# A change to a kernel

A Trainium2 kernel in raw Bass. Each change is traced through the code before it is run; then its result is given, and at the end why.

## The inputs

From the reference program:

~~~python
kernel_name = 'mk_gnn_resnorm_d1_gnn_r8_fce729'
_drawn_inputs = setup_inputs
def setup_inputs(seed: int=0):
    np.random.seed(seed)
    _w = jnp.asarray
    def _rec_inputs():
        import jax
        import jax.numpy as jnp
        _gk = jax.random.key(seed)
        x = -8.776e-05 + 1 * jax.random.normal(jax.random.fold_in(_gk, 1), (6250, 512), jnp.float32)
        _s = jax.random.randint(jax.random.fold_in(_gk, 2), (50000,), 0, 6250, jnp.int32)
        _d = jax.random.randint(jax.random.fold_in(_gk, 3), (50000,), 0, 6250, jnp.int32)
        _loop = jnp.arange(6250, dtype=jnp.int32)
        src = jnp.concatenate([_s, _d, _loop])
        dst = jnp.concatenate([_d, _s, _loop])
        _o = jnp.argsort(dst, stable=True)
        src = src[_o]
        dst = dst[_o]
        return (x, src, dst)
    x, src, dst = _rec_inputs()
    def _L0_gnn_setup():
        import jax, jax.numpy as jnp
        import numpy as np
        N_NODES = 1250
        N_EDGES = 20000
        D_IN = 512
        D_HID = 512
        D_OUT = 512
        def _gcn_norm(edge_index, n_nodes):
            loop = jnp.arange(n_nodes, dtype=edge_index.dtype)
            src = jnp.concatenate([edge_index[0], loop])
            dst = jnp.concatenate([edge_index[1], loop])
            deg = jax.ops.segment_sum(jnp.ones_like(dst, dtype=jnp.float32), dst, num_segments=n_nodes)
            dinv = jnp.where(deg > 0, jax.lax.rsqrt(jnp.maximum(deg, 1.0)), 0.0)
            norm = dinv[src] * dinv[dst]
            return (src, dst, norm)
        def _gcn_conv(x, W, b, src, dst, norm, n_nodes):
            xw = x @ W
            msg = xw[src] * norm[:, None]
            out = jax.ops.segment_sum(msg, dst, num_segments=n_nodes)
            return out + b
        key = jax.random.key(seed)
        ks = jax.random.split(key, 8)
        x = jax.random.normal(ks[0], (N_NODES, D_IN), dtype=jnp.float32)
        edge_index = jax.random.randint(ks[1], (2, N_EDGES), 0, N_NODES, dtype=jnp.int64)
        def glorot(k, fan_in, fan_out):
            s = jnp.sqrt(6.0 / (fan_in + fan_out))
            return jax.random.uniform(k, (fan_in, fan_out), dtype=jnp.float32, minval=-s, maxval=s)
        W1 = glorot(ks[2], D_IN, D_HID)
        W2 = glorot(ks[3], D_HID, D_OUT)
        W3 = glorot(ks[4], D_OUT, D_OUT)
        b1 = jnp.zeros((D_HID,), jnp.float32)
        b2 = jnp.zeros((D_OUT,), jnp.float32)
        b3 = jnp.zeros((D_OUT,), jnp.float32)
        return {'x': x, 'edge_index': edge_index, 'W1': W1, 'b1': b1, 'W2': W2, 'b2': b2, 'W3': W3, 'b3': b3}
    _L0_gnn_all = _L0_gnn_setup()
    _L0_gnn_in = {k: v for k, v in _L0_gnn_all.items() if k in ('W1', 'b1', 'W2', 'b2', 'W3', 'b3')}
    del _L0_gnn_all
    return {'x': x, 'src': src, 'dst': dst, 'L0_gnn_W1': _L0_gnn_in['W1'], 'L0_gnn_b1': _L0_gnn_in['b1'], 'L0_gnn_W2': _L0_gnn_in['W2'], 'L0_gnn_b2': _L0_gnn_in['b2'], 'L0_gnn_W3': _L0_gnn_in['W3'], 'L0_gnn_b3': _L0_gnn_in['b3']}
def setup_inputs(seed=0):
    import zlib
    import numpy as np
    out = dict(_drawn_inputs(seed))
    spreads = {'L0_gnn_b1': (0.0, 0.1), 'L0_gnn_b2': (0.0, 0.1), 'L0_gnn_b3': (0.0, 0.1)}
    factors = {}
    for name, (base, spread) in spreads.items():
        noise = np.random.default_rng([zlib.crc32(name.encode()), seed]).standard_normal(out[name].shape)
        drawn = base * np.exp(spread * noise) if base else spread * noise
        out[name] = jnp.asarray(drawn.astype(out[name].dtype))
    for name, factor in factors.items():
        out[name] = (out[name] * factor).astype(out[name].dtype)
    return out
~~~

## The kernel

This version passes the check below. Parts that the changes do not touch are left out, as marked.

~~~python
from contextlib import ExitStack
import concourse.bass as bass
from concourse import mybir
F32 = mybir.dt.float32
I32 = mybir.dt.int32
F32R = mybir.dt.float32r
BF16 = mybir.dt.bfloat16
U8 = mybir.dt.uint8
ALU = mybir.AluOpType
ACT = mybir.ActivationFunctionType
AX = mybir.AxisListType
P = 128
EPS = 1e-5
LAYERS = 3
# ... lines 15 to 19 left out
CPG = CPW * CPQ
RING_QUADS = 5
STORE_QUADS = 7
DENSE = 17
# ... lines 24 to 31 left out
BLOCK = 4
# ... lines 33 to 45 left out
def gcn_three_layers_resnorm(nc, x, src, dst, W1, b1, W2, b2, W3, b3, out):
    N, D = x.shape
# ... lines 48 to 50 left out
    LAST = N - (TILES - 1) * P
    LIST_STEPS = -(-E // (P * CPS))
# ... lines 53 to 58 left out
    TAIL_ROWS = FULL_ROWS - FULL_BLOCKS * P
    TAIL_EDGES = E - FULL_ROWS * P
    X_BATCH = 4
    LAST_WHOLE = LAST - LAST % 16
    LAST_PARTS = [(0, LAST_WHOLE), (LAST_WHOLE, LAST - LAST_WHOLE)]
# ... lines 64 to 69 stand in the diff
    CPB = GPB * LPG
    MIDS = 2 * P // LOW
    EDGES = E - N
    USED = -(-EDGES // P)
    GROUPS = -(-USED // CPG)
# ... lines 75 to 77 left out
    DENSE_GROUPS, EARLY_GROUPS = dense_groups(DENSE), dense_groups(EARLY_DENSE)
# ... lines 79 to 84 left out
    GROUP = [(layer, own) for layer in range(LAYERS) for own in range(FIRST[layer], GROUPS)]
# ... lines 86 to 88 left out
    GROUP_AT = [sum(layer < l for layer, own in GROUP) for l in range(LAYERS + 1)]
    QUAD_AT = [sum(GROUP[g][0] < l for g, a in QUAD) for l in range(LAYERS + 1)]
    QUADS_TO = [sum(h <= g for h, a in QUAD) for g in range(ALL_GROUPS)]
    LAYER_QUADS = [QUAD_AT[l + 1] - QUAD_AT[l] for l in range(LAYERS)]
    DENSE_QUADS = LAYER_QUADS[1]
    BLOCKS = (TILES - 1) // BLOCK + 1
    UNITS = BLOCKS * DENSE
    WINDOWS = DENSE * P // WINDOW
# ... lines 97 to 111 left out
    UNITS_TO = [0, DENSE_QUADS - 6, DENSE_QUADS - 24]
    LAST_TO = DENSE_QUADS - 3
    RING = STORE_QUADS * CPQ
    LOOP_TILES = TILES - 2
# ... lines 116 to 121 left out
    def unit_quads(layer):
        last = DENSE if layer == LAYERS - 1 else 0
        inner = UNITS - DENSE - last
        return ([-1] * DENSE + [UNITS_FROM + (UNITS_TO[layer] - UNITS_FROM) * k // inner for k in range(inner)]
                + [UNITS_TO[layer] + (LAST_TO - UNITS_TO[layer]) * k // DENSE for k in range(last)])
    UNIT_QUAD = [unit_quads(layer) for layer in range(LAYERS)]
    def load_quads(quads):
        at = [-1] * (BLOCK + 1)
        for b in range(2, BLOCKS):
            free = max(0, quads[(b - 1) * DENSE - 1] + 1)
            at += [free + (quads[b * DENSE] - 3 - free) * k // BLOCK for k in range(BLOCK)]
        return at
# ... lines 134 to 152 left out
    def finish_quads(layer):
        if layer > 0:
            sparse = [(first_quad(layer, LAST_GROUP[t] + 1), 0, t) for t in range(DENSE, LOOP_TILES)]
            return sorted(sparse + [(UNIT_QUAD[layer][UNITS - DENSE + t] + 1, 1, t) for t in range(DENSE)])
        ready = sorted([(first_quad(0, LAST_GROUP[t] + 1) + 2, 0, t) for t in range(EARLY_DENSE, LOOP_TILES)]
                       + [(UNIT0_QUAD[UNITS0 - EARLY_DENSE + t] + 3, 1, t) for t in range(EARLY_DENSE)])
        found, at = [], -2
        for q, late, t in ready:
            at = max(q, at + 2)
            found.append((at, late, t))
        return sorted(found)
    FINISH = [finish_quads(layer) for layer in range(LAYERS)]
    TURN_OF = [{t: k for k, (q, late, t) in enumerate(finish)} for finish in FINISH]
    def finished_at(layer, q):
        return [t for at, late, t in FINISH[layer] if at == q]
# ... lines 168 to 198 left out
    assert all(sorted(t for q, late, t in finish) == list(range(LOOP_TILES)) for finish in FINISH)
    assert all(LAST_GROUP[t] + 1 < GROUPS for t in range(LOOP_TILES)) and window_quad(WINDOWS - 1) < LAYER_QUADS[0] - 1
    assert all(q < LAYER_QUADS[layer] for layer in range(LAYERS) for q, late, t in FINISH[layer]) and EARLY[0] >= DENSE
    assert all(abs(a[0] - b[0]) > 1 for a, b in zip(FINISH[0], FINISH[0][1:])) and len(pair_of(0)) == PAIR and Y0_SLOTS == 2 * PAIR
# ... lines 203 to 208 left out
    y_dram = [nc.dram_tensor(f"y{l}_dram", [TILES * P, D], F32, kind="Internal").ap() for l in range(LAYERS)]
    with ExitStack() as ctx:
        def sb(name, shape, dt):
            return ctx.enter_context(nc.sbuf_tensor(name, shape, dt))
        def sem(name):
            return ctx.enter_context(nc.semaphore(name))
        acc = sb("acc", [P, (TILES + 1) * D], F32)
        kept = sb("kept", [P, 2, COLS], I32)
        src_idx = kept[:, 0, :]
        lo_f = kept[:, 1, :].bitcast(F32)
        idx_stage = sb("idx_stage", [P, CPS], I32)
        mask = sb("mask", [P, 2, GROUPS], F32)
        own_slot = sb("own_slot", [P, 1], F32)
        group_tile = sb("group_tile", [1, GROUPS], I32)
        mask0 = sb("mask0", [P, 2, BOUNDARY], F32)
        first_tiles = sb("first_tiles", [1, BOUNDARY], F32)
        h_sb = sb("h_sb", [P, D], F32)
        ident = sb("ident", [P, P], F32)
        ones = sb("ones", [P, P], F32)
        place_iota = sb("place_iota", [P, P], F32)
        tile_iota = sb("tile_iota", [P, TILES], F32)
        own_place = sb("own_place", [P, 1], F32)
        own_share = sb("own_share", [P, 1], F32)
        own_next = sb("own_next", [P, 1], F32)
        own_room = sb("own_room", [P, 1], F32)
        line_at = sb("line_at", [P, LINE_BLOCKS, PAIRS], F32)
        near_at = sb("near_at", [P, SHARE // NEAR], F32)
        share = sb("share", [P, 4], F32)
        line_idx = sb("line_idx", [P, LINE_BLOCKS, PAIRS], I32)
        tile_first = sb("tile_first", [P, TILES], F32)
        broken = sb("broken", [P, 13], F32)
        unordered = sb("unordered", [1, 1], I32)
# ... lines 241 to 247 stand in the diff
            row_sb = first("row_sb", [P, D], F32)
            y0_words = first("y0_words", [P, 4, D], F32)
            onehot = first("onehot", [P, STORE_QUADS, CPQ, P], F32)
            ring = first("ring", [P, RING, D], F32)
            w2_sb = first("w2_sb", [P, FB, D], F32)
            w123 = first("w123", [P, FB, D], F32)
            bias = first("bias", [P, LAYERS, D], F32)
        y_words = 2 * D
        wide0 = sb("wide0", [P, WIDE0_SLOTS, PAIR * P], F32R)
        y0_rows = sb("y0_rows", [P, 4, D], F32R)
        sb("below_dense", [P, STORE_QUADS * CPQ * P - y_words], F32)
        dense_last = sb("dense_last", [P, y_words], F32R)
        sb("ring_rows", [P, RING_QUADS * CPQ, D], F32)
        dense_first = sb("dense_first", [P, (RING - RING_QUADS * CPQ) * D], F32R)
        x_rows = sb("x_rows", [P, D], F32R)
        wide_a = sb("wide_a", [P, WIDE_SLOTS, D], F32R)
        dense_next = sb("dense_next", [P, 3 * y_words], F32R)
        above_dense = sb("above_dense", [P, D], F32R)
        assert RING - RING_QUADS * CPQ == 2 * (YSLOTS - 4) and WIDE_SLOTS == FB - 1
# ... lines 267 to 272 stand in the diff
        any_onehot = onehot[:, 0:QUADS, :, :].rearrange("p q c n -> p (q c) n")
        tmp = ring[:, 0:CPS, :].rearrange("p c d -> p (c d)")
        cut = [0]
        def carve(words):
# ... lines 277 to 299 left out
        counts_turned = h_sb[0:LIST_GROUPS, 0:2 * P]
        tile_hot = h_sb[0:LIST_GROUPS, 2 * P:2 * P + 2 * TILES].rearrange("g (k t) -> g k t", k=2)
        tile_col = h_sb[0:LIST_GROUPS, 2 * P + 2 * TILES:2 * P + 2 * TILES + 3]
# ... lines 303 to 358 left out
        y0_raw = [y0_words[:, 1, :], y0_words[:, 3, :], w2_sb[:, 2, :], w2_sb[:, 3, :]]
        a0_slots = [src_idx[:, CHUNKS:CHUNKS + PAIR * P // 4].bitcast(U8)]
        assert CHUNKS + PAIR * P // 4 <= COLS
        free_rows = y_rows[(TILES * (LAYERS - 1) - 1 - BLOCK) % YSLOTS]
        last_x = [free_rows[:, 0, :], bias[:, 2, :]]
        last_row = [row_sb, free_rows[:, 1, :]]
# ... lines 365 to 379 left out
        count_iota = row_sb[:, 0:WIDTH]
# ... lines 381 to 396 left out
        ps = ctx.enter_context(nc.psum_tensor("ps", [P, 8, 512], F32))
        ORDER_BANK, TURN_BANK, PRODUCT_BANK, DEG_BANK = 4, 4, 5, 7
        LAST_TURN_BANKS, LAST_PRODUCT_BANK = (4, 6), 2
        LIST_BANK, OWNER_BANK, HIGH_BANK = 2, 7, 0
        X_BANK, BIAS_BANK, IOTA_BANK = 4, 5, 7
# ... lines 402 to 410 left out
        x_spread = sem("x_spread")
# ... lines 412 to 469 left out
        y_ready = sem("y_ready")
        y_stored = sem("y_stored")
        y_early = sem("y_early")
        x_loaded = sem("x_loaded")
# ... lines 474 to 479 stand in the diff
        win_masks = sem("win_masks")
        win_summed = sem("win_summed")
        win_found = sem("win_found")
        win_loaded = sem("win_loaded")
# ... lines 484 to 546 left out
        def is_static(v, value):
            return isinstance(v, int) and v == value
        def node_rows(dram, t, a, rows):
            return dram[bass.ds(P * t + a, rows), :]
        def parts_of(t):
            return LAST_PARTS if is_static(t, TILES - 1) else [(0, P)]
        def parts_done(tiles):
            return 16 * (tiles + (len(LAST_PARTS) - 1 if tiles == TILES else 0))
        def tile_of(t):
            return acc[:, bass.ds(D * t, D)]
        @block.sync
        def _(sp):
# ... lines 559 to 590 left out
            for a, rows in LAST_PARTS:
# ... lines 592 to 597 left out
            def store_last_y0():
                sp.wait_ge(y0_scaled, TILES)
                sp.dma_start(node_rows(y_dram[0], TILES - 1, 0, P), acc[:, (TILES - 1) * D:TILES * D]).then_inc(y0_stored, 16)
            def store(layer, t):
                sp.wait_ge(y_ready, layer * TILES + t + 1)
                sp.dma_start(node_rows(y_dram[layer + 1], t, 0, P), acc[:, bass.ds(D * t, D)]).then_inc(y_stored, 16)
            def load_and_finish(t):
                if not is_static(t, 0):
                    sp.wait_ge(x_spread, t)
                for a, rows in parts_of(t):
                    sp.dma_start(x_sb[a:a + rows, :], node_rows(x, t, a, rows)).then_inc(x_loaded, 16)
                sp.wait_ge(o_ready, t + 1)
                for a, rows in parts_of(t):
                    sp.dma_start(node_rows(out, t, a, rows), row_sb[a:a + rows, :]).then_inc(o_stored, 16)
            def tile_work(layer, t):
                if layer < LAYERS - 1:
# ... lines 614 to 618 left out
            def load_y0(k):
# ... lines 620 to 624 left out
                sp.dma_start(y0_raw[k % Y0_SLOTS], node_rows(y_dram[0], k, 0, P)).then_inc(y0_loaded[k % Y0_SLOTS], 16)
# ... lines 626 to 659 left out
            def load_y(layer, tile):
# ... lines 661 to 663 left out
                sp.dma_start(y_rows[n % YSLOTS][:, 1, :], node_rows(y_dram[layer], source(tile), 0, P)).then_inc(y_loaded[n % YSLOTS], 16)
            def load_last_x():
                sp.wait_ge(dense_done, units_before(LAYERS - 1, BLOCKS - 1))
                sp.wait_ge(bias_spread, LAYERS - 1)
                for k in range(2):
                    t = LOOP_TILES + k
                    for a, rows in parts_of(t):
# ... lines 671 to 686 stand in the diff
                for q in range(LAYER_QUADS[0]):
                    store_a(q)
                    load_dense0(q)
                    for t in finished_at(0, q):
                        store_rows(0, t)
# ... lines 692 to 701 left out
                    load_b3()
                sp.wait_ge(y_early, 16 * BLOCK * layer)
                for k in range(1, BLOCK + 1):
                    load_y(layer, k)
# ... lines 706 to 711 stand in the diff
                for q in range(DENSE_QUADS):
                    for k in range(BLOCK + 1, TILES):
                        if LOAD_QUAD[layer][k] == q:
                            load_y(layer, k)
                    for u in range(DENSE + ASLOTS, UNITS):
                        if UNIT_QUAD[layer][u - ASLOTS] == q:
# ... lines 718 to 724 stand in the diff
                    t = LOOP_TILES + k
                    if layer < LAYERS - 1:
                        store(layer, t)
                    else:
                        sp.wait_ge(o_ready, t + 1)
                        for a, rows in parts_of(t):
                            sp.dma_start(node_rows(out, t, a, rows), last_row[k][a:a + rows, :]).then_inc(o_stored, 16)
            with order_holds(sp):
# ... lines 733 to 739 left out
                for layer in range(LAYERS):
# ... lines 741 to 749 left out
            with sp.Else():
# ... lines 751 to 757 left out
                for layer in range(LAYERS):
                    run_tiles(sp, lambda t: tile_work(layer, t))
            sp.wait_ge(o_stored, parts_done(TILES))
        @block.gpsimd
        def _(pool):
# ... lines 763 to 774 left out
            for row, by, width, base, down in rows:
                pool.iota(row, [[by, width]], base=base, channel_multiplier=down,
# ... lines 777 to 779 left out
            for row, by, width, base, down in rows:
                pool.iota(row, [[by, width]], base=base, channel_multiplier=down,
# ... lines 782 to 792 left out
            def gather(layer, s, rows, done):
                pool.indirect_dma_start(ring[:, s, :], None, y_dram[layer],
                                        bass.IndirectOffsetOnAxis(ap=rows, axis=0)).then_inc(done, 16)
# ... lines 796 to 827 left out
            def gather_any(layer, i):
                turn = pool.to_reg(layer * LIST_STEPS + 1 + i)
                rows_stored(layer)
                pool.wait_ge(any_staged, turn)
# ... lines 832 to 854 left out
        def _(pe):
# ... lines 856 to 898 left out
            at = [0]
# ... lines 900 to 990 left out
            def turn_done_tile(t):
                turn = TURN_OF[0][t]
# ... lines 993 to 997 left out
                if turn > 0:
                    pe.wait_ge(turn_copied, turn)
                    pe.wait_ge(h_ready, turn)
# ... lines 1001 to 1093 left out
            def first_layer():
                for q in range(LAYER_QUADS[0]):
# ... lines 1096 to 1105 left out
                    for t in finished_at(0, q + 1):
                        turn_done_tile(t)
                    for t in finished_at(0, q):
                        multiply_tile(TURN_OF[0][t], TURN_BANK)
# ... lines 1110 to 1114 left out
            def last_tiles(layer):
# ... lines 1116 to 1120 left out
                pe.wait_ge(h_ready, LOOP_TILES)
                for j in range(2):
                    rows = tile_of(LOOP_TILES + j)
# ... lines 1124 to 1126 left out
                for j in range(2):
                    pe.wait_ge(turn_copied, LOOP_TILES + j + 1)
# ... lines 1129 to 1142 left out
            with order_holds(pe):
# ... lines 1144 to 1148 left out
                for layer in range(LAYERS):
# ... lines 1150 to 1154 left out
            with pe.Else():
                at[0] = FB
# ... lines 1157 to 1167 left out
                for layer in range(LAYERS):
# ... lines 1169 to 1174 left out
        def _(act):
            act.wait_ge(consts_ready, CONSTS)
            act.copy(iota_ps, place_iota[:, :]).then_inc(iota_spread, 1)
            act.wait_ge(edges_turned, 1)
            act.copy(dst_f, turned[:, 0:COLS]).then_inc(dst_ready, 1)
# ... lines 1180 to 1182 left out
            def copy_weights(a, b):
                for k in range(a, b):
                    act.wait_ge(w_step, k + 1)
                    act.copy(dests[k], ps[:, 5 + k % 2, :]).then_inc(w_copied, 1)
            copy_weights(0, FB)
            act.wait_ge(deg_counted, COUNTS)
            act.copy(counts.rearrange("p (b n) -> p b n", b=COUNTS),
# ... lines 1190 to 1192 left out
            act.copy(counts_turned, ps[0:LIST_GROUPS, GROUP_BANK, 256:512]).then_inc(counts_ready, 1)
            def root():
                act.wait_ge(deg_ready, 1)
                act.activation(deg[:, 1, :], deg[:, 0, :], ACT.Sqrt).then_inc(sqrt_done, 1)
            def scale_x(t):
                act.activation(tile_of(t), tile_of(t), ACT.Copy, scale=dinv[:, t:t + 1]).then_inc(y0_scaled, 1)
            def stage_rows(t):
                if not is_static(t, 0):
                    act.wait_ge(tile_turned, t)
                act.activation(row_sb[:, :], tile_of(t), ACT.Copy).then_inc(tile_staged, 1)
            def keep_turned(t):
                act.wait_ge(tile_turned, t + 1)
                if not is_static(t, 0):
                    act.wait_ge(tile_multiplied, t)
                act.activation(turned_sb, ps[:, TURN_BANK, :], ACT.Copy).then_inc(turn_copied, 1)
            def scale_rows(layer, t, h=h_sb, turn=None):
                act.wait_ge(h_ready, (layer * TILES + 1) + (t if turn is None else turn))
                act.activation(tile_of(t), h[:, :], ACT.Copy, scale=dinv[:, bass.ds(t, 1)]).then_inc(y_ready, 1)
            def spread_bias(layer):
                if layer > 0:
                    if layer == LAYERS - 1:
                        act.wait_ge(b3_loaded, 16)
                    act.copy(ps[:, BIAS_BANK, :], bias[:, layer, :]).then_inc(bias_spread, 1)
            def spread_x(t):
                act.wait_ge(x_loaded, parts_done(TILES) if is_static(t, TILES - 1) else 16 * t + 16)
                if not is_static(t, 0):
                    act.wait_ge(ln_step, LN_STEPS * t + (2 - LN_STEPS))
                act.copy(ps[:, X_BANK, :], x_sb).then_inc(x_spread, 1)
# ... lines 1221 to 1226 stand in the diff
                    stage_rows(t)
                    keep_turned(t)
                if layer < LAYERS - 1:
                    scale_rows(layer, t)
                else:
                    spread_x(t)
                    std(t)
            def copy_slots(g):
# ... lines 1235 to 1238 left out
                act.copy(slots[0:rows, g % 2, :], ps[0:rows, g % BANKS, :]).then_inc(slots_copied, 1)
            def keep_windows(windows):
                for w in windows:
# ... lines 1242 to 1245 left out
                    act.copy(a_tiles[t % 2].rearrange("p (s n) -> p s n", n=P)[:, :, WINDOW * k:WINDOW * (k + 1)],
                             ps[:, window_bank(w), 0:WIDTH].rearrange("p (s n) -> p s n", n=WINDOW)).then_inc(win_kept, 1)
            def high_part(layer, tile):
# ... lines 1249 to 1253 left out
                act.copy(y_parts[n % YSLOTS][:, 0, :],
                         y_rows[n % YSLOTS][:, 1, :] if tile > 0 else tile_of(source(0))).then_inc(high_ready, 1)
            def high0(k):
# ... lines 1257 to 1259 left out
                act.copy(y0_high[k % Y0_SLOTS], y0_raw[k % Y0_SLOTS]).then_inc(high0_ready, 1)
            def widen_a0(u):
# ... lines 1262 to 1265 left out
                act.copy(wide0[:, u % WIDE0_SLOTS, 0:width], a0_slots[u % A0_SLOTS][:, 0:width]).then_inc(a0_ready, 1)
            def widen_a(layer, u):
# ... lines 1268 to 1272 left out
                act.copy(wide_a[:, n % WIDE_SLOTS, 0:width], a_slots[n % ASLOTS][:, 0:width]).then_inc(a_ready, 1)
            def dense_layer(layer):
                if layer == 1:
                    for k in range(2):
                        act.wait_ge(a_stored[k], 16 * ((DENSE + 1 - k) // 2))
                    act.wait_ge(tile_multiplied, TILES)
                high_part(layer, 0)
                for u in units_at(layer, -1):
# ... lines 1281 to 1300 stand in the diff
                    windows, units = windows_at(q), units0_at(q)
                    if q + 1 == QUADS_TO[g]:
                        copy_slots(g)
                    keep_windows(windows[:1 if units else 2])
                    for t in finished_at(0, q + 1):
                        keep_turned(TURN_OF[0][t])
# ... lines 1307 to 1309 left out
                    for t in finished_at(0, q):
                        scale_rows(0, t, h_sb, TURN_OF[0][t])
                    for k in splits0_at(q):
                        high0(k)
            def last_tiles(layer):
                if layer == 0:
                    act.wait_ge(dense0_done, UNITS0)
                    for k in range(2):
                        act.wait_ge(tile_turned, LOOP_TILES + k + 1)
                        act.activation(last_turned[k], ps[:, LAST_TURN_BANKS[k], :], ACT.Copy).then_inc(turn_copied, 1)
                for k in range(2):
# ... lines 1321 to 1327 stand in the diff
                act.wait_ge(x_all_loaded, 16 * (1 + len(LAST_PARTS)))
                for k in range(X_BATCHES):
                    for r in range(X_BATCH):
                        scale_x(X_BATCH * k + r)
# ... lines 1332 to 1334 left out
                for layer in range(LAYERS):
# ... lines 1336 to 1341 left out
            with act.Else():
# ... lines 1343 to 1345 left out
                act.wait_ge(x_all_loaded, 16 * (1 + len(LAST_PARTS)))
                for t in range(TILES):
                    scale_x(t)
                for layer in range(LAYERS):
# ... lines 1350 to 1352 left out
        def _(dve):
# ... lines 1354 to 1368 left out
            mark(dve.tensor_tensor(share[:, 1:2], own_share[:, :], near_dst[:, 0:1], ALU.subtract))
            mark(dve.tensor_tensor(share[:, 2:3], own_next[:, :], near_dst[:, SHARE:SHARE + 1], ALU.subtract))
            link(dve.tensor_tensor(share[:, 3:4], own_room[:, :], near_dst[:, 0:1], ALU.add))
            link(dve.tensor_scalar(owner, line_from, share[:, 1:2], None, ALU.is_ge))
            dve.scalar_tensor_tensor(out=owner, in0=line_from, scalar=share[:, 2:3], in1=owner,
                                     op0=ALU.is_lt, op1=ALU.mult).then_inc(owner_ready, 1)
# ... lines 1375 to 1387 left out
            link(dve.tensor_scalar(group_first, group_place.bitcast(I32), float(P), None, ALU.mult))
            link(dve.tensor_tensor(rel.rearrange("p (g c) -> p g c", c=LPG), used.rearrange("p (g c) -> p g c", c=LPG),
                                   group_first.unsqueeze(2).broadcast_to([P, LIST_GROUPS, LPG]), ALU.subtract))
# ... lines 1391 to 1402 left out
            def pack_ids():
                dve.wait_ge(line_found, 1)
                mark(dve.tensor_tensor(line_idx[:, :, :].rearrange("p b h -> p (b h)"),
                                       ps[:, OWNER_BANK, P // 2:P // 2 + LINE_BLOCKS * PAIRS],
                                       line_at[:, :, :].rearrange("p b h -> p (b h)"), ALU.add))
                mark(dve.scalar_tensor_tensor(out=packed, in0=here, scalar=SRC_BITS, in1=near_src,
                                              op0=ALU.logical_shift_left, op1=ALU.bitwise_or))
                mark(dve.tensor_scalar(sign, here, share[:, 0:1], None, ALU.subtract))
            def pack_moves():
# ... lines 1412 to 1414 left out
                mark(dve.tensor_tensor(ends, after, here, ALU.subtract))
            def drop_ends():
                caught_up()
                link(dve.tensor_scalar(moving, ends, -1.0, None, ALU.add))
                mark(dve.tensor_tensor(packed, packed, moving, ALU.bitwise_and))
            def check_loops():
                mark(dve.tensor_tensor(near_src, near_src, here, ALU.not_equal))
                caught_up()
                link(dve.scalar_tensor_tensor(out=near_src, in0=near_src, scalar=-1.0, in1=ends, op0=ALU.add, op1=ALU.add))
            def check_ends():
                link(dve.tensor_tensor(near_src, near_src, ends, ALU.mult))
                mark(dve.tensor_reduce(broken[:, 0:1], near_src, AX.X, ALU.max))
            def check_spread():
                spread = lists[:, 0:LIST_CHUNKS - SPAN]
                link(dve.tensor_tensor(spread, used[:, SPAN:LIST_CHUNKS], used[:, 0:LIST_CHUNKS - SPAN], ALU.subtract))
# ... lines 1430 to 1432 left out
                mark(dve.tensor_tensor(narrow[:, 0:at_line], near_dst[:, PAIR_REACH:LINE], near_dst[:, 0:at_line], ALU.subtract))
                link(dve.tensor_tensor(narrow[:, at_line:SHARE], far_dst, near_dst[:, at_line:SHARE], ALU.subtract))
                link(dve.tensor_reduce(broken[:, 10:11], narrow, AX.X, ALU.max))
                far = lists[:, 0:DENSE_CHUNKS + 2 * CPS]
                link(dve.tensor_tensor(far, used[:, 2:DENSE_CHUNKS + 2 * CPS + 2], used[:, 0:DENSE_CHUNKS + 2 * CPS], ALU.subtract))
# ... lines 1438 to 1486 left out
            link(dve.tensor_scalar(tile_col[:, 2:3], tile_col[:, 1:2], 1.0, None, ALU.add))
# ... lines 1488 to 1500 left out
            def keep_lines():
# ... lines 1502 to 1513 left out
                at = HIGH_BANK * 512 + EARLY_GROUPS * CPG
                dve.tensor_copy(first_tiles[:, :], turned[0:1, at:at + (BOUNDARY - 1) * CPG + 1:CPG]).then_inc(first_ready, 1)
                link(dve.tensor_copy(group_tile[:, :], turned[0:1, HIGH_BANK * 512:HIGH_BANK * 512 + CHUNKS:CPG]))
            def keep_groups():
# ... lines 1518 to 1520 left out
                mark(dve.tensor_tensor(line_vals.rearrange("p (w c) -> p w c", c=CPW), lo_f[:, 0:CHUNKS].rearrange("p (w c) -> p w c", c=CPW),
                                       firsts.unsqueeze(2).broadcast_to([P, CHUNKS // CPW, CPW]), ALU.subtract))
                dve.wait_ge(slots_ready, 1)
                mark(dve.tensor_scalar(slot_i, ps[:, IOTA_BANK, SLOT_AT:SLOT_AT + GROUPS], own_slot[:, 0:1], None, ALU.add))
                mark(dve.tensor_scalar(mask[:, 0, :], lows, own_place[:, 0:1], 0.5, ALU.is_le, ALU.mult))
# ... lines 1526 to 1531 left out
                dve.tensor_scalar(mask[:, 1, :], lows, own_place[:, 0:1], 0.5, ALU.is_gt, ALU.mult).then_inc(groups_ready, 1)
# ... lines 1533 to 1535 left out
                for part in range(2):
                    dve.scalar_tensor_tensor(out=mask0[:, part, :], in0=ps[:, GROUP_BANK, FIRST_AT:FIRST_AT + BOUNDARY],
                                             scalar=float(EARLY_DENSE - part), in1=mask[:, part, EARLY_GROUPS:EARLY_GROUPS + BOUNDARY],
                                             op0=ALU.is_ge, op1=ALU.mult).then_inc(mask0_ready, 1)
                dve.wait_ge(mask0_ready, 2)
            def invert_degrees(twice):
                d, root, t1 = deg[:, 0, :], deg[:, 1, :], deg[:, 2, :]
                dve.tensor_scalar(d, ps[:, DEG_BANK, 0:TILES], 1.0, None, ALU.add).then_inc(deg_ready, 1)
                dve.wait_ge(sqrt_done, 1)
                link(dve.reciprocal(root, root))
                link(dve.tensor_tensor(t1, root, root, ALU.mult))
                link(dve.tensor_tensor(t1, t1, d, ALU.mult))
                link(dve.tensor_scalar(t1, t1, -0.5, 1.5, ALU.mult, ALU.add))
                link(dve.tensor_tensor(dinv[:, :], root, t1, ALU.mult))
                dve.tensor_scalar(dinv_sum[:, :], dinv[:, :], twice, None, ALU.mult).then_inc(dinv_ready, 1)
# ... lines 1551 to 1572 left out
            def add_group(g, units=0):
# ... lines 1574 to 1582 left out
                for part in range(2):
                    rows = tile_of(t + part)
                    near = mask0[:, part, g:g + 1] if g < BOUNDARY else mask[:, part, own:own + 1]
                    dve.scalar_tensor_tensor(out=rows, in0=ps[:, PLACE_BANK, :], scalar=near,
                                             in1=rows, op0=ALU.mult, op1=ALU.add).then_inc(added, 1)
            def bias_rows(layer, t, h=h_sb, bank=PRODUCT_BANK, turn=None):
                k = t if turn is None else turn
                if layer == 0:
                    dve.wait_ge(tile_multiplied, k + 1)
                if h is h_sb and not (layer == 0 and is_static(k, 0)):
                    dve.wait_ge(y_ready, layer * TILES + k)
# ... lines 1594 to 1613 stand in the diff
                dve.wait_ge(w_loaded, 16 * 4)
                dve.wait_ge(ln_step, stats_done)
# ... lines 1616 to 1627 stand in the diff
                else:
                    norm_rows(t)
            def tiles_ready(layer):
                if layer == 0:
                    dve.wait_ge(y0_scaled, TILES)
# ... lines 1633 to 1635 left out
            def window_masks():
# ... lines 1637 to 1642 left out
                for b in range(WIN_BLOCKS):
                    if b > 0:
                        mark(dve.tensor_scalar(own_tile[:, b:b + 1], own_tile[:, 0:1], float(P // WPT * b), None, ALU.add))
                    mark(dve.tensor_scalar(own_node[:, b:b + 1], own_place[:, :], float(WINDOW), float(WINDOW * P * b), ALU.mult, ALU.add))
                dve.tensor_scalar(before_win, before_win, own_place[:, 0:1], None, ALU.is_gt).then_inc(win_masks, 1)
                caught_up()
            def find_windows():
                dve.wait_ge(win_summed, 1)
                for b in range(WIN_BLOCKS):
                    mark(dve.scalar_tensor_tensor(out=win_sums[:, 0:DENSE], in0=tile_iota[:, 0:DENSE], scalar=own_tile[:, b:b + 1],
                                                  in1=ps[:, BUILD_BANK, 0:DENSE], op0=ALU.is_equal, op1=ALU.mult))
                    mark(dve.scalar_tensor_tensor(out=win_sums[:, DENSE:2 * DENSE], in0=tile_iota[:, 0:DENSE], scalar=own_tile[:, b:b + 1],
                                                  in1=ps[:, BUILD_BANK, P:P + DENSE], op0=ALU.is_lt, op1=ALU.mult))
                    caught_up()
                    link(dve.tensor_reduce(win_first[:, b:b + 1], win_sums, AX.X, ALU.add))
                link(dve.tensor_tensor(win_first, win_first, own_node, ALU.subtract))
                mark(dve.tensor_scalar(win_limit, win_first, -1.0, float(DENSE_EDGES - HALF), ALU.mult, ALU.add))
                dve.tensor_copy(win_idx, win_first).then_inc(win_found, 1)
                caught_up()
            def value_windows():
# ... lines 1663 to 1671 left out
                link(dve.tensor_tensor(held, count_iota[:, 0:WIN_EDGES].unsqueeze(1).broadcast_to(wide), dst_win[:, :, 0:WIN_EDGES], ALU.subtract))
                for b in range(WIN_BLOCKS):
                    mark(dve.scalar_tensor_tensor(out=keep_win[:, b, :], in0=held[:, b, :], scalar=win_limit[:, b:b + 1],
                                                  in1=keep_win[:, b, :], op0=ALU.is_lt, op1=ALU.mult))
                caught_up()
                for b in range(WIN_BLOCKS):
                    mark(dve.tensor_scalar(held[:, b, :], dst_win[:, b, 0:WIN_EDGES], own_node[:, b:b + 1], None, ALU.subtract))
                caught_up()
                mark(dve.scalar_tensor_tensor(out=keep_win, in0=held, scalar=float(WINDOW), in1=keep_win, op0=ALU.is_lt, op1=ALU.mult))
                link(dve.scalar_tensor_tensor(out=v_win, in0=v_win, scalar=1.0, in1=held, op0=ALU.add, op1=ALU.add))
                caught_up()
                dve.tensor_tensor(v_win, v_win, keep_win, ALU.mult).then_inc(win_values, 1)
            def keep_columns(k):
                dve.wait_ge(win_turned, k + 1)
                columns = (v_cols, lo_cols)[k]
                for h in range(2):
                    dve.tensor_scalar(columns[:, h * WINDOWS:(h + 1) * WINDOWS], ps[:, TURN_BANKS[h], 0:WINDOWS],
                                      (-float(HALF + 1), 0.0)[k], None, ALU.add).then_inc(win_columns, 1)
                dve.wait_ge(win_columns, 2 * (k + 1))
            def stage_window(w):
                if w >= 2:
                    dve.wait_ge(win_built, w - 1)
                for h in range(2):
                    at = h * WINDOWS + w
                    dve.tensor_scalar(lo_hot[:, w % 2, h, :], v_iota[:, HALF:HALF + P], lo_cols[:, at:at + 1], None, ALU.is_equal)
                    one = dve.tensor_scalar(v_hot[:, w % 2, h, :], v_iota, v_cols[:, at:at + 1], None, ALU.is_equal)
# ... lines 1698 to 1709 left out
            def low_part(layer, tile):
                n = TILES * (layer - 1) + tile
                dve.wait_ge(high_ready, n + 1)
                dve.tensor_tensor(y_parts[n % YSLOTS][:, 1, :], y_rows[n % YSLOTS][:, 1, :] if tile > 0 else tile_of(source(0)),
                                  y_parts[n % YSLOTS][:, 0, :].bitcast(F32), ALU.subtract).then_inc(split_ready, 1)
            def low0(k):
                dve.wait_ge(high0_ready, k + 1)
                dve.tensor_tensor(y0_low[k % Y0_SLOTS], y0_raw[k % Y0_SLOTS], y0_high[k % Y0_SLOTS].bitcast(F32),
                                  ALU.subtract).then_inc(split0_ready, 1)
            def add0_unit(u, groups):
# ... lines 1720 to 1724 left out
                rows = tile_of(u % EARLY_DENSE)
                dve.scalar_tensor_tensor(out=rows, in0=ps[:, DENSE_BANKS[u % 2], :], scalar=0.5, in1=rows,
                                         op0=ALU.mult, op1=ALU.add).then_inc(dense0_added, 1)
            def add_unit(layer, u, groups):
# ... lines 1729 to 1733 left out
                rows = tile_of(u % DENSE)
                dve.scalar_tensor_tensor(out=rows, in0=ps[:, DENSE_BANKS[n % 2], :], scalar=0.5, in1=rows,
                                         op0=ALU.mult, op1=ALU.add).then_inc(dense_added, 1)
            def dense_layer(layer):
# ... lines 1738 to 1742 left out
                for q in range(DENSE_QUADS):
                    n = QUAD_AT[layer] + q
                    g, a = QUAD[n]
                    if q > 0:
                        for u in units_at(layer, q - 1):
                            add_unit(layer, u, max(GROUP_AT[layer], g - (1 if a == 0 else 0)))
                            units += 1
# ... lines 1750 to 1756 stand in the diff
                            dve.wait_ge(added, 2 * g)
# ... lines 1758 to 1766 stand in the diff
                    for u in units0_at(q - 1):
                        add0_unit(u, g - (1 if a == 0 else 0))
                    finish_quad(q)
                    for w in windows_at(q)[1:]:
# ... lines 1771 to 1773 left out
                    for t in finished_at(0, q):
                        bias_rows(0, t, h_sb, TURN_BANK, TURN_OF[0][t])
# ... lines 1776 to 1778 left out
            def last_tiles(layer):
                add_group(GROUP_AT[layer + 1] - 1, units_before(layer, BLOCKS) if layer > 0 else 0)
                dve.wait_ge(added, 2 * GROUP_AT[layer + 1])
                for k in range(2):
                    t = LOOP_TILES + k
# ... lines 1784 to 1790 stand in the diff
                n = TILES * i + t
                before = layer * LIST_STEPS * TILES
                dve.tensor_scalar(dst_off, dst_keep[:, bass.ds(CPS * i, CPS)], tile_first[:, bass.ds(t, 1)], None,
                                  ALU.subtract).then_inc(any_off, 1)
# ... lines 1795 to 1800 left out
                dve.tensor_tensor(tile_of(t), tile_of(t), ps[:, 0, :], ALU.add).then_inc(any_added, 1)
            linked = count[0]
            with order_holds(dve):
# ... lines 1804 to 1817 left out
                for layer in range(LAYERS):
# ... lines 1819 to 1824 left out
            with dve.Else():
# ... lines 1826 to 1843 left out
                for layer in range(LAYERS):
# ... lines 1845 to 1866 left out
~~~

## The check

Each version is built for the chip and then run in the instruction-level simulator with its race detector on. The run must end, and the outputs must be finite and agree with the reference within bounds. A version can fail by a data race, a semaphore race, a deadlock, NaN or inf, wrong values, a read of memory that it has not written, or a refusal by the build. The simulator fills memory that was never written with NaN and refuses most reads of bytes that still belong to an earlier tile. The race detector takes semaphore waits and drains, with what follows from them, as order. Queue order serves between TensorE's matmuls and transposes, except in the row-tile case below; on another engine it does not order a compute instruction's write after an earlier compute instruction's read, whatever the distance. It also counts as data races, when nothing orders them, two engines on one PSUM bank and 32-partition quadrant, reads included; two matmuls from different row tiles of one tiling mode into one bank and quadrant; and two Pool instructions in which different Q7 cores both read or both write the same 16 partitions, the cores being counted from each operand's start partition. A wait on an engine's compute instruction covers its earlier compute instructions. Most reads of SBUF or PSUM bytes last written under another tensor's name are refused, padding included.

## Change 1, to the kernel above

~~~diff
--- before.py
+++ after.py
@@ -64,6 +64,7 @@
     NEAR_PARTS = [(0, P - 16), (P - 16, 15)]
     X_BATCHES = (TILES - 1) // X_BATCH
     LN_STEPS = 6
+    NORM_STEPS = 5
     W_STEPS = 4 * FB + 4
     W_EARLY = 3 * FB + 2
     GPB = LIST_GROUPS // COUNTS
@@ -241,7 +242,7 @@
         dinv = sb("dinv", [P, TILES], F32)
         dinv_sum = sb("dinv_sum", [P, TILES], F32)
         deg = sb("deg", [P, 3, TILES], F32)
-        ln = sb("ln", [P, 12], F32)
+        ln = sb("ln", [P, 24], F32)
         with ExitStack() as shared:
             def first(name, shape, dt):
                 return shared.enter_context(nc.sbuf_tensor(name, shape, dt))
@@ -267,6 +268,7 @@
         wT, w23, w1_sb = (ring[:, CPS + k * FB:CPS + (k + 1) * FB, :] for k in range(3))
         w3_sb = w123
         x_sb = w2_sb[:, 0, :]
+        x_bufs = [x_sb, y0_words[:, 2, :]]
         turned_sb = w2_sb[:, 1, :]
         last_turned = [w2_sb[:, 2 + k, :] for k in range(2)]
         last_h = [h_sb, row_sb]
@@ -474,6 +476,9 @@
         last_x_loaded = sem("last_x_loaded")
         ln_step = sem("ln_step")
         std_ready = sem("std_ready")
+        norm_step = sem("norm_step")
+        root_ready = sem("root_ready")
+        scale_step = sem("scale_step")
         o_ready = sem("o_ready")
         o_stored = sem("o_stored")
         win_consts = sem("win_consts")
@@ -671,16 +676,16 @@
                         sp.dma_start(last_x[k][a:a + rows, :], node_rows(x, t, a, rows)).then_inc(last_x_loaded, 16)
             def load_x(k):
                 if k < LOOP_TILES:
-                    if k > 0:
-                        sp.wait_ge(x_spread, k)
-                    sp.dma_start(x_sb[:, :], node_rows(x, FINISH[LAYERS - 1][k][2], 0, P)).then_inc(x_loaded, 16)
+                    if k > 1:
+                        sp.wait_ge(x_spread, k - 1)
+                    sp.dma_start(x_bufs[k % 2], node_rows(x, FINISH[LAYERS - 1][k][2], 0, P)).then_inc(x_loaded, 16)
             def store_rows(layer, t):
                 k = TURN_OF[layer][t]
                 if layer < LAYERS - 1:
                     sp.wait_ge(y_ready, layer * TILES + k + 1)
                     sp.dma_start(node_rows(y_dram[layer + 1], t, 0, P), tile_of(t)).then_inc(y_early if t in EARLY else y_stored, 16)
                 else:
-                    load_x(k + 1)
+                    load_x(k + 2)
                     sp.wait_ge(o_ready, k + 1)
                     sp.dma_start(node_rows(out, t, 0, P), row_sb[:, :]).then_inc(o_stored, 16)
             def first_layer():
@@ -706,6 +711,7 @@
             def dense_layer(layer):
                 if layer == LAYERS - 1:
                     load_x(0)
+                    load_x(1)
                 for u in range(ASLOTS, DENSE + ASLOTS):
                     load_a(layer, u)
                 sp.wait_ge(y_stored, 16 * (TILES - BLOCK) * layer)
@@ -718,7 +724,10 @@
                             load_a(layer, u)
                     if layer == LAYERS - 1 and UNIT_QUAD[layer][UNITS - DENSE] + 1 == q:
                         load_last_x()
-                    for t in finished_at(layer, q):
+                    for t in finished_at(layer, q - (1 if layer == LAYERS - 1 else 0)):
+                        store_rows(layer, t)
+                if layer == LAYERS - 1:
+                    for t in finished_at(layer, DENSE_QUADS - 1):
                         store_rows(layer, t)
             def last_tiles(layer):
                 for k in range(2):
@@ -1221,6 +1230,15 @@
             def std(t):
                 act.wait_ge(ln_step, LN_STEPS * t + 5)
                 act.activation(ln[:, 9:10], ln[:, 8:9], ACT.Sqrt).then_inc(std_ready, 1)
+            def spread_turn(k):
+                act.wait_ge(x_loaded, 16 * k + 16)
+                if k > 0:
+                    act.wait_ge(norm_step, NORM_STEPS * (k - 1) + 2)
+                act.copy(ps[:, X_BANK, :], x_bufs[k % 2]).then_inc(x_spread, 1)
+            def root_turn(k):
+                at = 12 * (k % 2)
+                act.wait_ge(norm_step, NORM_STEPS * (k + 1))
+                act.activation(ln[:, at + 9:at + 10], ln[:, at + 8:at + 9], ACT.Sqrt).then_inc(root_ready, 1)
             def any_work(layer, t):
                 if layer == 0:
                     act.wait_ge(any_added, any_done(0))
@@ -1281,20 +1299,27 @@
                     widen_a(layer, u)
                 for q in range(DENSE_QUADS):
                     g = QUAD[QUAD_AT[layer] + q][0]
+                    if layer == LAYERS - 1:
+                        for t in finished_at(layer, q - 1)[-1:]:
+                            root_turn(TURN_OF[layer][t])
                     for tile in splits_at(layer, q):
                         high_part(layer, tile)
                     if QUAD_AT[layer] + q + 1 == QUADS_TO[g]:
                         copy_slots(g)
                     if layer == LAYERS - 1:
-                        for t in finished_at(layer, q):
-                            spread_x(TURN_OF[layer][t])
+                        done = finished_at(layer, q)
+                        for t in done:
+                            spread_turn(TURN_OF[layer][t])
+                            if t != done[-1]:
+                                root_turn(TURN_OF[layer][t])
                     for u in units_at(layer, q + 1):
                         widen_a(layer, u)
-                    for t in finished_at(layer, q):
-                        if layer == LAYERS - 1:
-                            std(TURN_OF[layer][t])
-                        else:
+                    if layer < LAYERS - 1:
+                        for t in finished_at(layer, q):
                             scale_rows(layer, t, h_sb, TURN_OF[layer][t])
+                if layer == LAYERS - 1:
+                    for t in finished_at(layer, DENSE_QUADS - 1)[-1:]:
+                        root_turn(TURN_OF[layer][t])
             def first_layer():
                 for q in range(LAYER_QUADS[0]):
                     g = QUAD[q][0]
@@ -1321,7 +1346,7 @@
                     if layer < LAYERS - 1:
                         scale_rows(layer, LOOP_TILES + k, last_h[k])
                     else:
-                        std(LOOP_TILES + k)
+                        root_turn(LOOP_TILES + k)
             with order_holds(act):
                 root()
                 act.wait_ge(dinv_ready, 1)
@@ -1594,20 +1619,16 @@
                 dve.scalar_tensor_tensor(out=h[:, :], in0=ps[:, bank, :] if layer == 0 else tile_of(t),
                                          scalar=dinv_sum[:, bass.ds(t, 1)], in1=bias[:, 0, :] if layer == 0 else ps[:, BIAS_BANK, :],
                                          op0=ALU.mult, op1=ALU.add).then_inc(h_ready, 1)
-            def norm_rows(t, last=None, turn=None):
+            def norm_rows(t):
                 row = h_sb[:, :]
-                k = t if turn is None else turn
-                done = LN_STEPS * k
-                if not is_static(k, 0):
-                    dve.wait_ge(o_ready, k)
+                done = LN_STEPS * t
+                if not is_static(t, 0):
+                    dve.wait_ge(o_ready, t)
                 dve.scalar_tensor_tensor(out=row, in0=tile_of(t), scalar=dinv_sum[:, bass.ds(t, 1)], in1=ps[:, BIAS_BANK, :],
                                          op0=ALU.mult, op1=ALU.add).then_inc(ln_step, 1)
-                if last is None:
-                    dve.wait_ge(x_spread, k + 1)
-                elif last == 0:
-                    dve.wait_ge(last_x_loaded, 16 * (1 + len(LAST_PARTS)))
+                dve.wait_ge(x_spread, t + 1)
                 dve.wait_ge(ln_step, done + 1)
-                dve.tensor_tensor(row, row, ps[:, X_BANK, :] if last is None else last_x[last], ALU.add).then_inc(ln_step, 1)
+                dve.tensor_tensor(row, row, ps[:, X_BANK, :], ALU.add).then_inc(ln_step, 1)
                 dve.wait_ge(ln_step, done + 2)
                 dve.bn_stats(ln[:, 0:6], row).then_inc(ln_step, 1)
                 stats_done = dve.to_reg(done + 3)
@@ -1616,12 +1637,40 @@
                 dve.bn_aggr(ln[:, 6:8], ln[:, 0:6]).then_inc(ln_step, 1)
                 dve.wait_ge(ln_step, done + 4)
                 dve.tensor_scalar(ln[:, 8:9], ln[:, 7:8], EPS, None, ALU.add).then_inc(ln_step, 1)
-                dve.wait_ge(std_ready, k + 1)
+                dve.wait_ge(std_ready, t + 1)
                 dve.reciprocal(ln[:, 10:11], ln[:, 9:10]).then_inc(ln_step, 1)
                 dve.wait_ge(ln_step, done + 6)
-                if last != 1 and not is_static(k, 0):
+                if not is_static(t, 0):
+                    dve.wait_ge(o_stored, 16 * t)
+                dve.tensor_scalar(row_sb[:, :], row, ln[:, 6:7], ln[:, 10:11], ALU.subtract, ALU.mult).then_inc(o_ready, 1)
+            norm_h = [h_sb[:, :], y0_words[:, 0, :]]
+            def begin_norm(k, t, last=None):
+                h, at, done = norm_h[k % 2], 12 * (k % 2), NORM_STEPS * k
+                if k > 1:
+                    dve.wait_ge(o_ready, k - 1)
+                dve.scalar_tensor_tensor(out=h, in0=tile_of(t), scalar=dinv_sum[:, t:t + 1], in1=ps[:, BIAS_BANK, :],
+                                         op0=ALU.mult, op1=ALU.add).then_inc(norm_step, 1)
+                if last is None:
+                    dve.wait_ge(x_spread, k + 1)
+                elif last == 0:
+                    dve.wait_ge(last_x_loaded, 16 * (1 + len(LAST_PARTS)))
+                dve.wait_ge(norm_step, done + 1)
+                dve.tensor_tensor(h, h, ps[:, X_BANK, :] if last is None else last_x[last], ALU.add).then_inc(norm_step, 1)
+                dve.wait_ge(norm_step, done + 2)
+                dve.bn_stats(ln[:, at:at + 6], h).then_inc(norm_step, 1)
+                dve.wait_ge(norm_step, done + 3)
+                dve.bn_aggr(ln[:, at + 6:at + 8], ln[:, at:at + 6]).then_inc(norm_step, 1)
+                dve.wait_ge(norm_step, done + 4)
+                dve.tensor_scalar(ln[:, at + 8:at + 9], ln[:, at + 7:at + 8], EPS, None, ALU.add).then_inc(norm_step, 1)
+            def finish_norm(k, last=None):
+                h, at = norm_h[k % 2], 12 * (k % 2)
+                dve.wait_ge(root_ready, k + 1)
+                dve.reciprocal(ln[:, at + 10:at + 11], ln[:, at + 9:at + 10]).then_inc(scale_step, 1)
+                dve.wait_ge(scale_step, k + 1)
+                if last != 1 and k > 0:
                     dve.wait_ge(o_stored, 16 * k)
-                dve.tensor_scalar(row_sb[:, :] if last is None else last_row[last][:, :], row, ln[:, 6:7], ln[:, 10:11], ALU.subtract, ALU.mult).then_inc(o_ready, 1)
+                dve.tensor_scalar(row_sb[:, :] if last is None else last_row[last][:, :], h, ln[:, at + 6:at + 7], ln[:, at + 10:at + 11],
+                                  ALU.subtract, ALU.mult).then_inc(o_ready, 1)
             def rows(layer, t):
                 if layer < LAYERS - 1:
                     bias_rows(layer, t)
@@ -1750,7 +1799,11 @@
                     finish_quad(n)
                     if a == 0 and q > 0:
                         add_group(g - 1, units_before(layer, 0) + units)
-                    for t in finished_at(layer, q):
+                    if layer == LAYERS - 1:
+                        for t in finished_at(layer, q - 1)[-1:]:
+                            finish_norm(TURN_OF[layer][t])
+                    done = finished_at(layer, q)
+                    for t in done:
                         if t < DENSE:
                             dve.wait_ge(dense_added, units_before(layer, 0) + units)
                         else:
@@ -1758,9 +1811,14 @@
                         if layer < LAYERS - 1:
                             bias_rows(layer, t, turn=TURN_OF[layer][t])
                         else:
-                            norm_rows(t, turn=TURN_OF[layer][t])
+                            begin_norm(TURN_OF[layer][t], t)
+                            if t != done[-1]:
+                                finish_norm(TURN_OF[layer][t])
                     for tile in splits_at(layer, q):
                         low_part(layer, tile)
+                if layer == LAYERS - 1:
+                    for t in finished_at(layer, DENSE_QUADS - 1)[-1:]:
+                        finish_norm(TURN_OF[layer][t])
             def first_layer():
                 for q in range(LAYER_QUADS[0]):
                     g, a = QUAD[q]
@@ -1784,7 +1842,10 @@
                     if layer < LAYERS - 1:
                         bias_rows(layer, t, last_h[k], LAST_PRODUCT_BANK + k)
                     else:
-                        norm_rows(t, k)
+                        begin_norm(t, t, k)
+                if layer == LAYERS - 1:
+                    for k in range(2):
+                        finish_norm(LOOP_TILES + k, k)
             def stage_any(i):
                 dve.tensor_copy(idx_stage[:, :], src_idx[:, bass.ds(CPS * i, CPS)]).then_inc(any_staged, 1)
             def add_any(layer, i, t):
~~~

### Trace

1. The hunks, in the diff's order.
   - Constants: `NORM_STEPS = 5`; `ln` grows from 12 to 24 words per partition.
   - Buffers: `x_bufs` pairs `x_sb` with `y0_words[:, 2, :]`. New semaphores are `norm_step`, `root_ready` and `scale_step`.
   - SP: `load_x(k)` waits for `x_spread` k - 1 when k > 1 and alternates buffers. All loads still increment `x_loaded`. `load_x(0)` and `load_x(1)` open the last layer, and `store_rows` calls `load_x(k + 2)`. Last-layer stores move one quad later.
   - ACT: `spread_turn` copies an x buffer to bank 4, and `root_turn` takes the square root in one half of `ln`. The quad's last root moves to the next quad. `last_tiles` uses `root_turn`.
   - DVE: `norm_rows` serves only the fallback. `begin_norm` and `finish_norm` use `h_sb` or `y0_words[:, 0, :]` by parity. The quad's last finish moves one quad later, and both last tiles begin before either finishes.

2. Space: `ln` adds 48 bytes per partition, and the second buffers are views of an existing tensor. The growth is small.

3. Do the new views overlay something live? The first pool places `row_sb` (D words), then `y0_words` (4D). The second places `wide0`, then `y0_rows` (4D). The assertion `Y0_SLOTS == 2 * PAIR`, with four entries in `y0_raw`, gives PAIR 2. If `wide0` also has two slots, it takes 2 * 256 = 512 words, exactly `row_sb`, so `y0_words` lies under `y0_rows`. `y0_rows` serves the layer-0 dense work. Before the last layer begins, SP has already passed layer 1's `sp.wait_ge(y_stored, 16 * (TILES - BLOCK) * layer)`, which follows finished layer-0 rows. The carving of `a_slots` and the other names is left out, so full disjointness cannot be read here.

4. First reads under the right name: `load_x(1)` writes `y0_words[:, 2, :]` before ACT copies it for turn 1. `begin_norm(1)` writes `y0_words[:, 0, :]` before its add reads it. `h_sb` is the turn-0 buffer, as before. These reads are not of old `y0_rows` contents.

5. x buffer reuse: `load_x(2)` overwrites `x_bufs[0]` after `x_spread` 1, which means spread 0 is complete. `load_x(3)` waits for 2, and `load_x(46)` waits for 45, so spread 44 has read buffer 0. Reuse is guarded by `sp.wait_ge(x_spread, k - 1)`.

6. Does each spread know that its own load has landed? Take turn 0. SP issues `load_x(0)` and then `load_x(1)`. Neither waits: `if k > 1` excludes both. Each carries `.then_inc(x_loaded, 16)`. ACT then runs `act.wait_ge(x_loaded, 16 * k + 16)` with k = 0, so it waits for 16 out of a possible 32.
   - Nothing makes load 1 start after load 0's completion. Eight units from load 0 and eight from load 1 also make 16. If nothing else orders its copy after load 0, ACT could then copy `x_sb` with part of tile data missing.
   - The Trainium skill's DMA page says an HWDGE DMA's increments come from independently finishing engines, that completion is not FIFO per issuing engine, and that two in-flight DMAs on one semaphore can let the first threshold pass early. Shared SP issue order therefore does not close this.

7. Does a later dependency restore the order? For turn 1 the threshold is 32. `load_x(2)` itself waits only for `x_spread` 1, and `spread_turn(0)` itself waits only for 16 on `x_loaded`. These waits alone do not keep load 2 from being outstanding with load 1. In a middle turn, k = 20, the threshold is 336; `load_x(21)` needs spread 19 and can be outstanding with load 20. The last looped turn, 46, has threshold 752 and no load after it, so all 47 loads are needed. That total wait is sound, but it comes after the earlier copies.
   - In the old code `load_x(k)` waited for `x_spread` k, which follows completion of load k - 1, so only one load was in flight. The change removes that separation without splitting the semaphore. The neighbouring `y_loaded[n % YSLOTS]` uses a semaphore per slot, while `last_x_loaded` is awaited at its full total. Neither arrangement protects `x_loaded`.

8. The PSUM X bank: spread 1 waits for `norm_step` 2, the completed add of turn 0. Spread 20 waits for 5 * 19 + 2 = 97. DVE's add for turn k waits for `x_spread` k + 1. ACT write and DVE read alternate in bank 4.

9. Statistics and the row buffers: `begin_norm` advances by five, and `root_turn(k)` waits for 5(k + 1). The reciprocal waits for `root_ready`, and the final scale waits for `scale_step`. Begin 2 waits for `o_ready` 1, so turn 0 has finished reading both h and its half of `ln`. Begin 48 waits for `o_ready` 47, which covers turn 46. These reuse distances match the two halves.

10. Could the delay deadlock? With one finished tile, DVE begins k at q, ACT roots it at q + 1 and DVE finishes it there. SP then waits for `o_ready` k + 1 in that iteration. With two tiles, loads k and k + 1 are already permitted after store k - 1, and finish k needs only that store. Three in one quad would need load k + 2 from a later SP quad. The exact `FINISH` list depends on lines left out, but dense finishes span 21 quads for 17 tiles, and sparse finishes are much sparser, so no three-tile quad is shown.

11. The tail: `finished_at(layer, DENSE_QUADS - 1)` is drained on all three engines. Turns 47 and 48 both begin, then ACT roots them in order. `finish_norm(47, 0)` waits for `o_stored` 752 before writing `row_sb`. Turn 48 writes `last_row[1]`, a different buffer. No cycle appears.

12. Ranking: the first-met fault is the shared `x_loaded` at turn 0. Taken by itself, its wait for 16 can be met by increments of either load. A stale x row is a possible consequence, but the ambiguous semaphore wait precedes that read. The forecast is a semaphore race; the left-out memory layout is secondary.

Verdict before the run: it fails with a semaphore race (chance of passing: 7 in 100).

### Result

The version failed with a semaphore race.

~~~text
SemaphoreRace: Activation (I-22917) waits for semaphore $172 x_loaded >= 432, which can be met by SP (I-1889) (incremented it to 432) and also by SP (I-1893) (incremented it to 448): on hardware the wait may pass after either.
~~~

## Trying a fix

Steps 6 and 7 found this fault. Activation's `x_loaded >= 432` is turn 26's wait, 16 * 26 + 16; SP I-1889 and I-1893 are likely loads 26 and 27. A repair can count each buffer's loads separately, with both prefetches kept.

~~~diff
--- before.py
+++ after.py
@@ -479,4 +479,5 @@
         norm_step = sem("norm_step")
         root_ready = sem("root_ready")
+        x_turn_loaded = [sem(f"x_turn_loaded{k}") for k in range(2)]
         scale_step = sem("scale_step")
         o_ready = sem("o_ready")
@@ -679,5 +680,5 @@
                     if k > 1:
                         sp.wait_ge(x_spread, k - 1)
-                    sp.dma_start(x_bufs[k % 2], node_rows(x, FINISH[LAYERS - 1][k][2], 0, P)).then_inc(x_loaded, 16)
+                    sp.dma_start(x_bufs[k % 2], node_rows(x, FINISH[LAYERS - 1][k][2], 0, P)).then_inc(x_turn_loaded[k % 2], 16)
             def store_rows(layer, t):
                 k = TURN_OF[layer][t]
@@ -1232,5 +1233,5 @@
                 act.activation(ln[:, 9:10], ln[:, 8:9], ACT.Sqrt).then_inc(std_ready, 1)
             def spread_turn(k):
-                act.wait_ge(x_loaded, 16 * k + 16)
+                act.wait_ge(x_turn_loaded[k % 2], 16 * (k // 2) + 16)
                 if k > 0:
                     act.wait_ge(norm_step, NORM_STEPS * (k - 1) + 2)
~~~

Turn k now waits for the (k // 2 + 1)th load of its own buffer. Load k + 2 waits for `x_spread` k + 1, which follows spread k and its wait, so no uncounted increment can meet it. The fallback keeps `x_loaded` for itself. Two more semaphores should fit. The main remaining risk is an overlap of `y0_words` with carved views in the left-out lines, or a data race that this one hid; the traced waits make a pass likely. Chance of passing: 82 in 100.

The patched version passed the check.

The run confirms that each parity's count now identifies its own load, with both prefetches, the alternating buffers and the delayed finishes kept. It cures the fault and adds no order between the two loads in flight; it gives up nothing but two semaphores. The fallback's `x_loaded` needs no such split, since each tile's load waits for the spread of the tile before it, and the two parts of the last tile are awaited at their full total. The pass does not prove the left-out overlays for every case, and the patched version was not run on a chip.

## Why change 1 failed

The rule, from the Trainium skill's DMA page, is that when two DMAs in flight share a semaphore, a count below the total of both does not show that either has landed. Before the change load k waited for `x_spread` k, and so for load k - 1's full count.

A chip would be exposed as well: the increments come from engines that finish independently, and the page reports stale data from this pattern on trn2. Harm from this kernel on a chip is not run.

The trace in hindsight. The verdict was right. Step 6 decided it and step 7 supplied the general turn. Step 12 is not borne out in "the first-met fault is the shared `x_loaded` at turn 0": the message names turn 26. Step 10's "dense finishes span 21 quads for 17 tiles" is slightly off: 21 is `LAST_TO` minus `UNITS_TO` for the last layer, and since 21 * 16 // 17 = 19 the finishes fall within 20 quads, still with no three in one quad among them. Steps 3 and 10 rested partly on left-out lines. The patched version shares those layouts and the delayed finishes, so its pass settles those doubts for the check only.

To carry over. When a DMA load is double-buffered, check whether the next load is ordered after the wait on the previous one, or after that load's completion. If it is ordered after neither, a threshold on their shared semaphore that does not count both loads does not show which buffer landed.
